# A change to a kernel

A Trainium2 kernel in raw Bass. Each change is traced through the code before it is run; then its result is given, and at the end why.

## The inputs

From the reference program:

~~~python
kernel_name = 'mk_macaron_d1_jaxref_r8_5af665'
~~~

The reference program's inputs, by name, type and shape:

~~~text
L0_attn_x: float32 [4, 512, 128]
L0_attn_Wq: float32 [128, 128]
L0_attn_bq: float32 [128]
L0_attn_Wk: float32 [128, 128]
L0_attn_bk: float32 [128]
L0_attn_Wv: float32 [128, 128]
L0_attn_bv: float32 [128]
L0_attn_Wp: float32 [128, 128]
L0_attn_bp: float32 [128]
L0_attn_Wo: float32 [128, 128]
L0_attn_bo: float32 [128]
L0_attn_u: float32 [1, 16, 1, 8]
L0_attn_v: float32 [1, 16, 1, 8]
L0_ffn_ln1_g: float32 [128]
L0_ffn_ln1_b: float32 [128]
L0_ffn_w1: float32 [512, 128]
L0_ffn_b1: float32 [512]
L0_ffn_ln2_g: float32 [512]
L0_ffn_ln2_b: float32 [512]
L0_ffn_w2: float32 [128, 512]
L0_ffn_b2: float32 [128]
~~~

## The kernel

This version passes the check below. Parts that the changes do not touch are left out, as marked.

~~~python
from contextlib import ExitStack
import numpy as np
import concourse.bass as bass
from concourse import mybir
F32 = mybir.dt.float32
F16 = mybir.dt.float16
U32 = mybir.dt.uint32
ALU = mybir.AluOpType
ACT = mybir.ActivationFunctionType
AX = mybir.AxisListType
B, S, D = 4, 512, 128
H, HP = 16, 8
HID = 512
NT = B * S // 128
HC = HID // 128
NI = 8
NQ = S // 4 // NI
NG = S // NI
KB = S // 32
EPS = 1e-5
SCALE = float(HP) ** -0.5
NP = NQ // 2
ZW = 2 * S - NI
ZB0 = S - NI + 2
STEPS = (27, 22)
TURN_STEPS = ({1: 1, 4: 2, 8: 3}, {0: 1, 3: 2, 6: 3})
XHAT1_STEPS = {12: 0, 16: 1, 19: 2, 22: 3}
TURN1_STEPS = {14: 0, 18: 1, 20: 2, 23: 3}
QK_STEPS = {17: 0, 20: 1, 22: 2, 24: 3}
QK_BANKS = ((0, 1), (0, 1), (4, 5), (0, 1))
VW = S + S // NI
V_GROUPS = 4 * B
V_EARLY = 6
LOADS_EVEN = 11
LOADS_ODD = 9
LOADS_POOL = 13
EARLY = 2 * HP
LOADS = 17
ZR = ZW - ZB0
def macaron_kernel(nc, ins, out):
    x_d, w12_d, vectors_d, rows_d, wqkv_d, wo_d, wp_emb_d, ident_d = ins
    qs_dram = nc.dram_tensor("qs_scratch", (D, 2, B, VW), F16, kind="Internal").ap()
    qc_dram = nc.dram_tensor("qc_scratch", (H, B, 2, HP, 2, S), F16, kind="Internal").ap()
    kc_dram = nc.dram_tensor("kc_scratch", (H, B, 2, HP, 2, S), F16, kind="Internal").ap()
    z_dram = nc.dram_tensor("z_scratch", (D, 2, 4, 2 * S), F16, kind="Internal").ap()
    at_dram = nc.dram_tensor("attn_scratch", (H, HP, 16, 128), F32, kind="Internal").ap()
    with ExitStack() as ctx:
        def sb(name, shape, dt=F32):
            return ctx.enter_context(nc.sbuf_tensor(name, shape, dt))
        def sem(name):
            return ctx.enter_context(nc.semaphore(name))
        x = sb("x", [128, NT, D])
        xT = sb("xT", [128, B * S])
        xh = sb("xh", [128, 4, D])
        ident = sb("ident", [128, 128])
        ones = sb("ones", [128, 128])
        w1T = sb("w1T", [128, HID], F16)
        w2c = sb("w2c", [128, HC, D + 1])
        mean16 = sb("mean16", [128, 1], F16)
        half_const = sb("half_const", [128, D])
        rows = sb("rows", [128, 2, D])
        wo_sb = sb("wo_sb", [128, D])
        vectors = sb("vectors", [128, 20])
        cols = sb("cols", [128, 32])
        minus_half = sb("minus_half", [128, 8])
        stat = sb("stat", [128, 4, 6])
        mv = sb("mv", [128, NT, 2])
        rs = sb("rs", [128, NT])
        gmean = sb("gmean", [128, NT])
        gvar = sb("gvar", [128, NT])
        grs = sb("grs", [128, NT])
        stage_q = sb("stage_q", [128, 2, B * NI, 2, NG], F16)
# ... lines 73 to 76 left out
        negmax = sb("negmax", [128, 8])
        rowsum = sb("rowsum", [128, H * NQ])
        pT = sb("pT", [128, 2, NQ, S])
        v_rep = sb("v_rep", [128, B * KB, D])
        v_diag = sb("v_diag", [128, 2, B * KB, 4, HP])
        sqsum = sb("sqsum", [128, 512])
        o_sb = sb("o_sb", [128, 2, 128])
        pairs = [ctx.enter_context(nc.psum_tensor(f"pair{i}", [128, 2, 512], F32)) for i in range(4)]
        ps = [pairs[i // 2][:, i % 2, :] for i in range(8)]
        pTf = pT[:, :, :, :].rearrange("p a q s -> p (a q s)")
        wq_sb, wk_sb, wv_sb, wp_sb = (pTf[:, 128 * n:128 * n + 128] for n in range(4))
        embT = pTf[:, 512:1024]
        wq_s = pTf[:, 2048:2176]
        w2g = pTf[:, 2176:2688].rearrange("p (c n) -> p c n", c=HC)
        w2b = pTf[:, 2688:3200].rearrange("p (c n) -> p c n", c=HC)
        pf = pTf[:, 3584:4096]
        half = pTf[:, 10240:14336].bitcast(F16).rearrange("p (a n) -> p a n", a=4)
        uh, ul, kh, kl = (half[:, n, :] for n in range(4))
        VQ = 2 * (14336 - 8192)
        vl = pTf[:, 8192:8192 + B * VW // 2].bitcast(F16).rearrange("p (b n) -> p b n", b=B)
        vh = pTf[:, 14336:14336 + B * VW // 2].bitcast(F16).rearrange("p (b n) -> p b n", b=B)
        k_full = pTf[:, 9344:9344 + S]
        zs = pTf[:, 10240:12288].bitcast(F16).rearrange("p (a n) -> p a n", a=4)
        w1_sb = pTf[:, 14336:14848].rearrange("p (c n) -> p c n", c=HC)
        w2_sb = pTf[:, 14848:15360]
        tern = pTf[:, 15360:16384].rearrange("p (a n) -> p a n", a=2)
        tmp_t = pTf[:, 4096:5120].rearrange("p (a n) -> p a n", a=2)
        vrf = v_rep[:, :, :].rearrange("p a n -> p (a n)")
        xT_high, xT_low = (vrf[:, n:n + 1024].bitcast(F16) for n in (0, 1024))
# ... lines 106 to 108 left out
        attnT = xT[:, :]
        rec = pTf[:, 2048:2304]
        rec_tokens = pTf[:, 2560:3584].rearrange("p (a n) -> p a n", a=2)
        recx = pTf[:, 4096:6144].rearrange("p (q h e) -> p q h e", q=NQ, h=H)
        g1c, lb1c, bqc, uc, vc, bkc, bpc = (vectors[:, n:n + 1] for n in range(7))
        g2c, lb2c, b1c = (vectors[:, n:n + HC] for n in (7, 11, 15))
# ... lines 115 to 121 left out
        minus_pivot = cols[:, 17:18]
        x_in = [sem(f"x_in{b}") for b in range(B)]
        w_in = sem("w_in")
        vectors_in = sem("vectors_in")
        rows_in = sem("rows_in")
        pos_weights_in = sem("pos_weights_in")
        ident_in = sem("ident_in")
        qkv_weights_in = sem("qkv_weights_in")
        wo_in = sem("wo_in")
        step_ready = sem("step_ready")
        half_step_ready = sem("half_step_ready")
        gelu_b1_ready = sem("gelu_b1_ready")
        pivot_summed = sem("pivot_summed")
        pivot_ready = sem("pivot_ready")
        wq_scaled = sem("wq_scaled")
        ones_set = sem("ones_set")
        wsum_ready = sem("wsum_ready")
        wtotal_ready = sem("wtotal_ready")
        dve_step = sem("dve_step")
# ... lines 141 to 163 left out
        v_mm = sem("v_mm")
# ... lines 165 to 170 left out
        v_copied = [sem("v_copied_even"), sem("v_copied_odd")]
# ... lines 172 to 186 left out
        probs_ready = sem("probs_ready")
        pT_ready = sem("pT_ready")
# ... lines 189 to 202 left out
        def x_made(eng, f, t):
            if f == 0:
                eng.wait_ge(x_in[t // 4], 16)
            elif f == 1:
                eng.wait_ge(ff[0]["x_new"], t + 1)
            else:
                eng.wait_ge(x_attn, t // 4 + 1)
        block = ctx.enter_context(nc.Block())
        def sums(m):
            g, c = divmod(m, HC)
            return (HC - 1) * g + max(c, 1)
        def moments(g):
            return pairs[1 + g % 2]
        def out_tile(t):
            return moments(t // 4)[:, t % 4 // 2, t % 2 * (D + 1):(t % 2 + 1) * (D + 1)]
        def v_bank(n):
            return 2 + n % 2 if n < V_EARLY else 2 + (n - V_EARLY) % 4
        def v_groups(step):
            early = [k + 1 for k in QK_STEPS if QK_STEPS[k] < B - 1]
            if step in early:
                return range(2 * early.index(step), 2 * early.index(step) + 2)
            return range(V_EARLY, V_GROUPS) if step - 1 in QK_STEPS else ()
        def score_pair(n):
            return pairs[(0, 1, 3)[n % 3]]
        def slot_before(h, n):
            return h * NP + (n - 2) if n >= 3 else h * NP + ((6, 7, 5)[n] + 1 - NP)
        def v_tiles(n):
            return v_rep[:, 4 * n:4 * n + 4, :].rearrange("p a n -> p (a n)")
        SQ0 = 2 * (D + 1) + 2
        def ln_bank(f, g):
            return 6 + g % 2
        def by_row(n, dst, src):
            if n == 0:
                return (dst.rearrange("p (j i g) -> p j i g", j=4, i=NI),
                        src.rearrange("p (j g i) -> p j i g", j=4, i=NI))
            return dst.rearrange("p (i g) -> p i g", i=NI), src.rearrange("p (g i) -> p i g", i=NI)
        def stage_content(eng, h, par, b, done):
            rows32 = qc_dram.rearrange("h b a p d n -> h b (a p d) n")[h][b]
            dst = stage_c[32 * b:32 * b + 32, par, :].rearrange("r (j b m) -> r j b m", j=4, b=B)[:, :, b]
            eng.dma_start(dst, rows32.rearrange("r (j m) -> r j m", j=4)).then_inc(done, 16)
        def stage_keys(eng, h, par, done):
            eng.dma_start(stage_k[:, par, :], kc_dram.rearrange("h b a p d n -> h (b a p d) n")[h]).then_inc(done, 16)
        def first_keys(eng, b, done):
            c = slice(b * S, (b + 1) * S)
            for a in range(2):
                r = 32 * b + 16 * a
                eng.dma_start(stage_k[r:r + 16, 0, :], rep_ap(half[0:HP, 2 + a, c], [(0, 2), (1, S)]))\
                    .then_inc(done, 16)
        def stage_queries(eng, h, par, done, rows_i=range(NI)):
            q_rows = qs_dram.rearrange("(h p) t b n -> h (p t) b n", p=HP)[h]
            for ii in rows_i:
                i = NI - 1 - ii
                dst = stage_q[16 * ii:16 * ii + 16, par, :, :, :].rearrange("r (b i) k g -> r b i (k g)", b=B)[:, :, i]
                eng.dma_start(dst, q_rows[:, :, i * NG:(i + 2) * NG]).then_inc(done, 16)
        def write_queries(eng, b, r, done):
            eng.dma_start(qs_dram[r, :, b, :], rep_ap(vl[r, b, :], [(VQ, 2), (1, VW)])).then_inc(done, 16)
        def write_content(eng, b, h0, h1, done):
            c = slice(b * S, (b + 1) * S)
            for a in range(2):
                eng.dma_start(qc_dram[h0:h1, b, a].rearrange("h p d n -> h (p d n)"), half[HP * h0:HP * h1, 0:2, c])\
                    .then_inc(done, 16)
        def write_keys(eng, b):
            c = slice(b * S, (b + 1) * S)
            for a in range(2):
                eng.dma_start(kc_dram[:, b, a].rearrange("h p d n -> h (p d n)"),
                              rep_ap(half[:, 2 + a, c], [(0, 2), (1, S)])).then_inc(k_out, 16)
        def rep_ap(view, dims):
            return bass.AP(view.tensor, view.offset, [list(view.ap[0])] + [list(d) for d in dims])
        @block.sync
        def _(sp):
            xv = x_d.rearrange("b (t p) d -> b p t d", p=128)
            for b in range(B):
                sp.dma_start(x[:, 4 * b:4 * b + 4, :], xv[b]).then_inc(x_in[b], 16)
            sp.dma_start(pTf[:, 384:1024], wp_emb_d).then_inc(pos_weights_in, 16)
            sp.dma_start(pTf[:, 0:384], wqkv_d).then_inc(qkv_weights_in, 16)
            sp.dma_start(wo_sb[:, :], wo_d).then_inc(wo_in, 16)
            sp.wait_ge(pos_split, 2)
            for t in range(2):
                sp.dma_start(z_dram[:, t, :, :], zs).then_inc(z_out, 16)
            def stage_pos(h, par):
                z_rows = z_dram.rearrange("(h p) t k n -> h (p t) k n", p=HP)[h]
                for low in range(2):
                    for kind, lo, at, n in ((low, 0, 0, S), (2 + low, ZB0, S, ZR)):
                        zr = z_rows[:, kind, :]
                        src = bass.AP(zr.tensor, zr.offset + lo, [[1, NI]] + [list(zr.ap[0])] + [[1, n]])
                        sp.dma_start(stage_z[:, par, low, at:at + n], src).then_inc(staged[par], 16)
# ... lines 289 to 322 left out
            def stage(h, par):
                stage_pos(h, par)
                for b in range(B):
                    stage_content(sp, h, par, b, staged[par])
                stage_keys(sp, h, par, staged[par])
                stage_queries(sp, h, par, staged[par])
            sp.wait_ge(scores_ready, NP)
            stage(2, 0)
            def send_o(h, par):
                sp.wait_ge(o_ready, h + 1)
                sp.dma_start(at_dram[h].rearrange("p j n -> j p n"),
                             o_sb[:, par, :]).then_inc(o_out[par], 16)
# ... lines 335 to 342 left out
            def read_o(h):
                sp.dma_start(attnT[HP * h:HP * h + HP, :], at_dram[h]).then_inc(attn_in, 16)
# ... lines 345 to 360 left out
        def _(pool):
# ... lines 362 to 369 left out
            nc.gpsimd.memset(v_diag[:, 0, :, :, :], 0.0).then_inc(v_diag_zero, 1)
            def ln_rstd(f, g, groups=1):
                s = ln[f]
                tiles = slice(4 * g, 4 * (g + groups))
                var, r = mv[:, tiles, 1], rs[:, tiles]
                pool.wait_ge(s["mean"], tiles.stop)
                m, a = (1.0, EPS) if f == 1 else (1 + EPS, EPS * EPS)
                nc.gpsimd.tensor_scalar(r, var, m, a, ALU.mult, ALU.add).then_inc(s["rstd0_"], groups)
                pool.wait_ge(s["rstd0_"], g + groups)
                nc.gpsimd.tensor_tensor(r, r, minus_half[:, 0:4 * groups], ALU.pow).then_inc(s["rstd"], groups)
            def ln_low(f, g):
                s = ln[f]
                c = slice(g * 512, (g + 1) * 512)
                pool.wait_ge(s["xT"], 2 * g + 2)
                nc.gpsimd.tensor_tensor(xT_low[:, c], xT[:, c], xT_high[:, c], ALU.subtract)\
                    .then_inc(s["xT_low"], 1)
            def ffn(f):
                s = ff[f]
                for n in range(STEPS[f]):
                    if n in TURN_STEPS[f] and (f == 0 or n):
                        ln_low(2 * f, TURN_STEPS[f][n])
                    if n in (1, 3) and f == 0:
                        ln_rstd(2 * f, (1, 3).index(n) + 2)
                    g = (n - 2) // 4
                    if n % 4 == 2 and g < B:
                        pool.wait_ge(ln[2 * f]["xhat"], 4 * g + 4)
                        if n == 2 and f == 0:
                            pool.wait_ge(const_ready, 1)
                        part = x[:, 4 * g:4 * g + 4, :]
                        nc.gpsimd.tensor_tensor(part, part, rep_ap(half_const[:, :], [(0, 4), (1, D)]), ALU.add)\
                            .then_inc(s["x_const"], 1)
                    g = (n - 8) // 4
                    if n % 4 == 0 and 0 <= g < B:
                        r, v = grs[:, 4 * g:4 * g + 4], gvar[:, 4 * g:4 * g + 4]
                        pool.wait_ge(s["gvar"], g + 1)
                        nc.gpsimd.tensor_scalar(r, v, 0.0, EPS, ALU.max, ALU.add).then_inc(s["gvar_eps"], 1)
                        pool.wait_ge(s["gvar_eps"], g + 1)
                        nc.gpsimd.tensor_tensor(r, r, minus_half[:, 0:4], ALU.pow).then_inc(s["grstd"], 1)
                    if f == 1:
                        continue
                    if n % 4 == 1 and 0 <= (n - 9) // 4 < B:
                        ln_rstd(1, (n - 9) // 4)
                    if n - 1 in QK_STEPS:
                        b = QK_STEPS[n - 1]
                        pool.wait_ge(q_split, 2 * b + 1)
                        nc.gpsimd.tensor_copy(vl[:, b, S:VW], vl[:, b, 1:NG + 1]).then_inc(v_extended, 1)
                        nc.gpsimd.tensor_copy(vh[:, b, S:VW], vh[:, b, 1:NG + 1]).then_inc(v_extended, 1)
                        if b < B - 1:
                            c = slice(b * S, (b + 1) * S)
                            pool.wait_ge(k_high, 2 * b + 2)
                            nc.gpsimd.tensor_tensor(kl[:, c], k_full, kh[:, c], ALU.subtract).then_inc(k_split, 1)
                        if b < B - 1:
                            pool.wait_ge(k_split, b + 1)
                            first_keys(pool, b, staged_pool)
                    if n in (22, 24, 26):
                        b = (22, 24, 26).index(n)
                        pool.wait_ge(u_out[b], 32)
                        stage_content(pool, 0, 0, b, staged_pool)
            ln_rstd(0, 0)
            ln_low(0, 0)
            ln_rstd(0, 1)
            ffn(0)
            pool.wait_ge(stage_zero, 6)
# ... lines 433 to 435 left out
            def spread_v(h, par):
                for quad in range(4):
                    q = slice(32 * quad, 32 * quad + 32)
                    pool.wait_ge(v_diag_ready, h * 4 + quad)
                    nc.gpsimd.tensor_copy(v_diag[q, par, :, quad, :],
                                          v_rep[q, :, bass.ds(h * HP, HP)]).then_inc(v_diag_ready, 1)
            nc.gpsimd.memset(v_diag[:, 1, :, :, :], 0.0).then_inc(v_diag_zero, 1)
            pool.wait_ge(v_diag_zero, 2)
            for par in range(2):
                pool.wait_ge(v_copied[par], V_GROUPS // 2)
            spread_v(0, 0)
            pool.wait_ge(q_out, 16 * B)
# ... lines 448 to 475 left out
        def _(act):
            act.dma_start(pTf[:, 14336:15360], w12_d).then_inc(w_in, 16)
            act.dma_start(ident[:, :], ident_d).then_inc(ident_in, 16)
            act.dma_start(vectors[:, :], vectors_d).then_inc(vectors_in, 16)
            act.dma_start(rows[:, :, :].rearrange("p a n -> p (a n)"),
                          bass.AP(rows_d.tensor, rows_d.offset, [[0, 128], [1, 2 * D]])).then_inc(rows_in, 16)
            def ln_evac(f, g):
                s = ln[f]
                act.wait_ge(s["turned"], 4 * g + 4)
                c = slice(g * 512, (g + 1) * 512)
                src = ps[ln_bank(f, g)]
                if f == 1:
                    nc.scalar.activation(xT[:, c], src, ACT.Copy).then_inc(s["xT"], 1)
                else:
                    nc.scalar.activation(xT_high[:, c], src, ACT.Identity, scale=g1c, bias=lb1c)\
                        .then_inc(s["xT"], 1)
                    nc.scalar.activation(xT[:, c], src, ACT.Identity, scale=g1c, bias=lb1c)\
                        .then_inc(s["xT"], 1)
            def q_high_halves(b):
                if b == 0:
                    act.wait_ge(bias_cols_ready, 2)
                    act.wait_ge(z_out, 16 * 2)
                act.wait_ge(q_mm, b + 1)
                for n, (hi, bias) in enumerate(((vh[:, b, 0:S], qvc), (uh[:, b * S:(b + 1) * S], quc))):
                    dst, src = by_row(1 - n, hi, ps[QK_BANKS[b][0]])
                    nc.scalar.activation(dst, src, ACT.Identity, bias=bias).then_inc(q_high, 1)
            def k_high_half(b):
                act.wait_ge(k_mm, b + 1)
                nc.scalar.activation(kh[:, b * S:(b + 1) * S], ps[QK_BANKS[b][1]], ACT.Identity, bias=bkc).then_inc(k_high, 1)
                if b < B - 1:
                    if b:
                        act.wait_ge(k_split, b)
                    nc.scalar.activation(k_full, ps[QK_BANKS[b][1]], ACT.Identity, bias=bkc).then_inc(k_high, 1)
            def ffn(f):
                s = ff[f]
                for n in range(STEPS[f]):
                    g, c = divmod(n, HC)
                    if n < NT:
                        act.wait_ge(s["hid"], n + 1)
                        if g >= 2:
                            act.wait_ge(s["ffn"], 4 * (g - 1))
                        nc.scalar.activation(ge[:, n % 8, :], ps[n % 2], ACT.Gelu, scale=wstep[:, 0:1],
                                             bias=b1c[:, c:c + 1]).then_inc(s["gelu"], 1)
                    if n in TURN_STEPS[f]:
                        ln_evac(2 * f, TURN_STEPS[f][n])
                    m = n - 1
                    if 0 <= m < NT:
                        act.wait_ge(s["gelu"], m + 1)
                        if m == 0 and f == 0:
                            act.wait_ge(pivot_ready, 1)
                        if m >= 3:
                            act.wait_ge(s["sq_summed"], sums(m - 3))
                        nc.scalar.activation(sq[:, m % 3, :], ge[:, m % 8, :], ACT.Square,
                                             bias=minus_pivot).then_inc(s["squared"], 1)
                    if f == 1:
                        continue
                    if n == 5:
                        act.wait_ge(pos_mm, 1)
                        nc.scalar.activation(pf, ps[5], ACT.Identity, bias=bpc).then_inc(pos_f, 1)
                    if n in TURN1_STEPS:
                        ln_evac(1, TURN1_STEPS[n])
                    if n - 1 in QK_STEPS:
                        q_high_halves(QK_STEPS[n - 1])
                        k_high_half(QK_STEPS[n - 1])
                    for m in v_groups(n - 1):
                        if m % 2 == 0:
                            act.wait_ge(v_mm, m + 1)
                            nc.scalar.activation(v_tiles(m), ps[v_bank(m)], ACT.Copy).then_inc(v_copied[0], 1)
            act.wait_ge(vectors_in, 16)
            nc.scalar.activation(gelu_b1, b1c, ACT.Gelu).then_inc(gelu_b1_ready, 1)
            ln_evac(0, 0)
            act.wait_ge(tern_turned, 1)
            nc.scalar.activation(w1T[:, :], ps[0], ACT.Copy).then_inc(w1_ready, 1)
            ffn(0)
            def exp_tile(h, q):
                if q % 2 == 0:
                    act.wait_ge(max_ready, h * NP + (q // 2 + 1))
                    if not (isinstance(h, int) and h * NQ + q < 6):
                        act.wait_ge(pT_ready, slot_before(h, q // 2))
                nc.scalar.activation(probs[:, q % 6, :], score_pair(q // 2)[:, q % 2, :], ACT.Exp,
                                     bias=negmax[:, q % 8:q % 8 + 1],
                                     accum_out=rowsum[:, bass.ds(h * NQ + q, 1)]).then_inc(probs_ready, 1)
            def take_o(h, par, pair):
                act.wait_ge(av_ready, h + 1)
                if not (isinstance(h, int) and h < 2):
                    act.wait_ge(o_out[par], pair * 16)
                nc.scalar.activation(o_sb[:, par, :], ps[4 + par][:, 0:128], ACT.Copy).then_inc(o_ready, 1)
            for h in range(2):
                for q in range(NQ):
                    exp_tile(h, q)
            for h in range(2, 4):
                for q in range(NQ):
                    exp_tile(h, q)
                    if q == 3:
                        take_o(h - 2, h % 2, 0)
            with act.Fori(0, (H - 4) // 2) as it:
                for k in range(2):
                    for q in range(NQ):
                        exp_tile(it * 2 + (4 + k), q)
                        if q == 3:
                            take_o(it * 2 + (2 + k), k, it + 1)
# ... lines 577 to 579 left out
            for b in (1, 3):
                for n in range(4):
                    act.wait_ge(rec_turned, n + 1)
                    nc.scalar.activation(
                        rec_tokens[:, b // 2, :].rearrange("p (j q i) -> p q j i", j=4, q=NQ)[:, 4 * n:4 * n + 4],
                        ps[n].rearrange("p (q j b i) -> p b q j i", q=4, j=4, b=B)[:, b],
                        ACT.Copy).then_inc(rec_out, 1)
            ln_evac(2, 0)
            ffn(1)
        @block.vector
        def _(dve):
            steps = [0]
            def chain(ins):
                ins.then_inc(dve_step, 1)
                steps[0] += 1
                dve.wait_ge(dve_step, steps[0])
            def ln_stats(f, g):
                s = ln[f]
                for t in range(4 * g, 4 * g + 4):
                    x_made(dve, f, t)
                    if t == 4 * g and (g or f):
                        dve.wait_ge(ln[f if g else f - 1]["mean"], 4 * g if g else NT)
                    nc.vector.bn_stats(stat[:, t % 4, :], x[:, t, :]).then_inc(s["stat"], 1)
                for t in range(4 * g, 4 * g + 4):
                    dve.wait_ge(s["stat"], t + 1)
                    nc.vector.bn_aggr(mv[:, t, :], stat[:, t % 4, :]).then_inc(s["mean"], 1)
            def ln_xhat(f, t):
                s = ln[f]
                dve.wait_ge(s["rstd"], t // 4 + 1)
                if t >= 4:
                    dve.wait_ge(s["turned"], t - 3)
                nc.vector.tensor_scalar(xh[:, t % 4, :], x[:, t, :], mv[:, t, 0:1], rs[:, t:t + 1],
                                        ALU.subtract, ALU.mult).then_inc(s["xhat"], 1)
            def ln_xhats(f, g):
                for t in range(4 * g, 4 * g + 4):
                    ln_xhat(f, t)
            def ternary(n, w):
                sc = wscale[:, n:n + 1]
                nc.vector.tensor_scalar(tmp_t[:, 0, :], w, sc, 0.5, ALU.mult, ALU.is_gt)
                chain(nc.vector.tensor_scalar(tmp_t[:, 1, :], w, sc, -0.5, ALU.mult, ALU.is_lt))
                nc.vector.tensor_tensor(tern[:, n, :], tmp_t[:, 0, :], tmp_t[:, 1, :], ALU.subtract)\
                    .then_inc(tern_ready, 1)
                dve.wait_ge(tern_ready, n + 1)
# ... lines 623 to 640 left out
            dve.wait_ge(step_ready, 1)
            nc.vector.tensor_scalar(half_step, wstep[:, 1:2], 0.5, None, ALU.mult).then_inc(half_step_ready, 1)
            ln_xhats(0, 1)
            dve.wait_ge(pivot_summed, 1)
            chain(nc.vector.tensor_reduce(pivot_sum, ps[5][:, 0:HC], AX.X, ALU.add, negate=True))
            nc.vector.tensor_scalar(minus_pivot, pivot_sum, 1.0 / HID, None, ALU.mult).then_inc(pivot_ready, 1)
            dve.wait_ge(vectors_in, 16)
            dve.wait_ge(tern_turned, 2)
# ... lines 649 to 654 left out
            def centre_w2():
                dve.wait_ge(w2g_ready, 1)
                dve.wait_ge(w2_summed, 1)
                nc.vector.scalar_tensor_tensor(w2c[:, :, 0:D], rep_ap(ps[4][:, 0:D], [(0, HC), (1, D)]),
                                               -1.0 / HID, w2g, ALU.mult, ALU.add).then_inc(w2_ready, 1)
                dve.wait_ge(rows_in, 16)
                dve.wait_ge(const_summed, 1)
                nc.vector.scalar_tensor_tensor(half_const[:, :], b2_row, 0.5, ps[2][:, 0:D],
                                               ALU.mult, ALU.add).then_inc(const_ready, 1)
            def split_positions():
                dve.wait_ge(pos_f, 1)
                dve.wait_ge(zs_zero, 1)
                chain(nc.vector.tensor_copy(zs[:, 0, 0:S], pf))
                nc.vector.tensor_copy(zs[:, 2, S + 1:2 * S], zs[:, 0, 0:S - 1]).then_inc(pos_split, 1)
                chain(nc.vector.tensor_tensor(zs[:, 1, 0:S], pf, zs[:, 0, 0:S], ALU.subtract))
                nc.vector.tensor_copy(zs[:, 3, S + 1:2 * S], zs[:, 1, 0:S - 1]).then_inc(pos_split, 1)
            def query_biases():
                for dst, src in ((quc, uc), (qvc, vc)):
                    chain(nc.vector.tensor_tensor(dst, bqc, src, ALU.add))
                    nc.vector.tensor_scalar(dst, dst, SCALE, None, ALU.mult).then_inc(bias_cols_ready, 1)
                dve.wait_ge(qkv_weights_in, 16)
                nc.vector.tensor_scalar(wq_s, wq_sb, SCALE, None, ALU.mult).then_inc(wq_scaled, 1)
            def add_attention(b):
                dve.wait_ge(wo_mm, b + 1)
                dve.wait_ge(x_bo, B)
                nc.vector.tensor_tensor(x[:, 4 * b:4 * b + 4, :], x[:, 4 * b:4 * b + 4, :],
                                        ps[4 + b % 2].rearrange("p (t n) -> p t n", t=4), ALU.add)\
                    .then_inc(x_attn, 1)
            def ffn(f):
                s = ff[f]
                for n in range(STEPS[f]):
                    g = (n - 8) // 4
                    if n % 4 == 0 and 0 <= g < B:
                        cols4 = slice(4 * g, 4 * g + 4)
                        dve.wait_ge(s["ffn"], 4 * g + 4)
                        dve.wait_ge(s["sq_mean"], g + 1)
                        mean = moments(g)[:, :, 0:2 * (D + 1)].rearrange("p a (t n) -> p a t n", t=2)[:, :, :, D]
                        nc.vector.tensor_scalar(gmean[:, cols4].rearrange("p (a t) -> p a t", a=2), mean,
                                                minus_pivot, None, ALU.add).then_inc(s["gmean"], 1)
                        dve.wait_ge(s["gmean"], g + 1)
                        nc.vector.tensor_tensor(gmean[:, cols4], gmean[:, cols4], gmean[:, cols4], ALU.mult)\
                            .then_inc(s["gmean_sq"], 1)
# ... lines 697 to 700 left out
                    g, c = divmod(m, HC)
                    if 0 <= m < NT and c:
                        dve.wait_ge(s["squared"], m + 1)
                        if m > 1:
                            dve.wait_ge(s["sq_summed"], sums(m) - 1)
                        if c == 1 and g:
                            dve.wait_ge(s["sq_split"], 2 * g)
                        nc.vector.tensor_tensor(sqsum[:, :], sq[:, (m - 1) % 3, :] if c == 1 else sqsum[:, :], sq[:, m % 3, :],
                                                ALU.add).then_inc(s["sq_summed"], 1)
                    if 0 <= m < NT and c == HC - 1:
                        dve.wait_ge(s["sq_summed"], sums(m))
                        if g:
                            dve.wait_ge(s["sq_mean"], g)
                        nc.vector.tensor_copy(sq_high, sqsum[:, :]).then_inc(s["sq_split"], 1)
                        dve.wait_ge(s["sq_split"], 2 * g + 1)
                        nc.vector.tensor_tensor(sq_low, sqsum[:, :], sq_high, ALU.subtract).then_inc(s["sq_split"], 1)
                    g = (n - 9) // 4
                    if n % 4 == 1 and 0 <= g < B:
                        dve.wait_ge(s["grstd"], g + 1)
                        dve.wait_ge(s["x_const"], g + 1)
                        for t in range(4 * g, 4 * g + 4):
                            nc.vector.scalar_tensor_tensor(x[:, t, :], out_tile(t)[:, 0:D], grs[:, t:t + 1],
                                                           x[:, t, :], ALU.mult, ALU.add).then_inc(s["x_new"], 1)
                    if f == 1:
                        continue
                    if n in (3, 5):
                        ln_xhats(0, (n + 1) // 2)
                    if n == 3:
                        ln_stats(0, 3)
                    if n == 6:
                        split_positions()
                    if n == 7:
                        query_biases()
                    if n % 4 == 1 and 0 <= (n - 9) // 4 < B:
                        ln_stats(1, (n - 9) // 4)
                    if n in XHAT1_STEPS:
                        ln_xhats(1, XHAT1_STEPS[n])
                    if n - 1 in QK_STEPS:
                        q_low_halves(QK_STEPS[n - 1])
                        if QK_STEPS[n - 1] == B - 1:
                            k_low_half(B - 1)
                    for m in v_groups(n - 1):
                        if m % 2:
                            dve.wait_ge(v_mm, m + 1)
                            nc.vector.tensor_copy(v_tiles(m), ps[v_bank(m)]).then_inc(v_copied[1], 1)
            def q_low_halves(b):
                c = slice(b * S, (b + 1) * S)
                dve.wait_ge(q_high, 2 * b + 2)
                for n, (hi, lo, bias) in enumerate(((vh[:, b, 0:S], vl[:, b, 0:S], qvc), (uh[:, c], ul[:, c], quc))):
                    dst, src = by_row(1 - n, lo, ps[QK_BANKS[b][0]])
                    high = by_row(1 - n, hi, ps[QK_BANKS[b][0]])[0]
                    for j in range(4 if n else 1):
                        part = (slice(None), j) if n else (slice(None),)
                        ins = nc.vector.scalar_tensor_tensor(dst[part], src[part], bias, high[part],
                                                             ALU.add, ALU.subtract)
                    ins.then_inc(q_split, 1)
            def k_low_half(b):
                c = slice(b * S, (b + 1) * S)
                dve.wait_ge(k_high, 2 * b + 1)
                nc.vector.scalar_tensor_tensor(kl[:, c], ps[QK_BANKS[b][1]], bkc, kh[:, c], ALU.add, ALU.subtract)\
                    .then_inc(k_split_last, 1)
# ... lines 762 to 766 left out
            def row_max(h, n):
                dve.wait_ge(scores_ready, h * NP + (n + 1))
                nc.vector.tensor_reduce(negmax[:, 2 * n % 8:2 * n % 8 + 2], score_pair(n)[:, :, :], AX.X,
                                        ALU.max, negate=True).then_inc(max_ready, 1)
            def turn(h, par, n):
                dve.wait_ge(probs_ready, h * NQ + (2 * n + 2))
                if n == 0 and isinstance(h, int) and h == 1:
                    for b in range(B):
                        dve.wait_ge(u_out[b], 32)
                    dve.wait_ge(k_out, 32 * B)
                    dve.wait_ge(q_out, 16 * B)
                if n == 0 and not (isinstance(h, int) and h < 2):
                    dve.wait_ge(av_ready, h - 1)
                nc.vector.transpose(pT[:, par, 2 * n:2 * n + 2, :].rearrange("p a s -> p (a s)"),
                                    probs[:, 2 * n % 6:2 * n % 6 + 2, :].rearrange("p a s -> p (a s)"))\
                    .then_inc(pT_ready, 1)
            def head(h, par, first=False):
                for n in range(NP):
                    row_max(h, n)
                    if n >= 1:
                        turn(h, par, n - 1)
                    elif not first:
                        turn(h - 1, 1 - par, NP - 1)
# ... lines 790 to 806 left out
            def scale_attention(b):
                for n in range(4):
                    dve.wait_ge(rec_turned, n + 1)
                    r = ps[n].rearrange("p (q j b i) -> p b q j i", q=4, j=4, b=B)[:, b]
                    a = av[:, b, 4 * n:4 * n + 4]
                    ins = nc.vector.tensor_tensor(a, a, r, ALU.mult)
                ins.then_inc(attn_scaled, 1)
# ... lines 814 to 824 left out
        def _(pe):
# ... lines 826 to 829 left out
            def turn_weights(n, bank):
                pe.wait_ge(tern_ready, n + 1)
                for c in range(HC):
                    ins = nc.tensor.transpose(bank[:, c * 128:(c + 1) * 128],
                                              tern[:, n, c * 128:(c + 1) * 128], ident[:, :])
                ins.then_inc(tern_turned, 1)
            def ln_turn(f, t):
                s = ln[f]
                g = t // 4
                pe.wait_ge(s["xhat"], t + 1)
                if g >= 2:
                    pe.wait_ge(s["xT"], (g - 1) * (1 if f == 1 else 2))
                elif f == 1:
                    pe.wait_ge(ln[0]["xT"], 2 * B)
                nc.tensor.transpose(ps[ln_bank(f, g)][:, (t % 4) * 128:(t % 4 + 1) * 128], xh[:, t % 4, :],
                                    ident[:, :]).then_inc(s["turned"], 1)
            def mean_squares(s, g):
                pe.wait_ge(s["sq_split"], 2 * g + 2)
                for t in range(4):
                    k = slice(t * 128, (t + 1) * 128)
                    o = moments(g)[:, 0, SQ0 + t:SQ0 + t + 1]
                    mm(o, sq_high[:, k], mean16[:, :], start=True, stop=False)
                    ins = mm(o, sq_low[:, k], mean16[:, :], start=False, stop=True)
                ins.then_inc(s["sq_mean"], 1)
            def ffn(f):
                s = ff[f]
                for n in range(STEPS[f]):
# ... lines 857 to 896 left out
                    if n == 3:
                        pe.wait_ge(pos_weights_in, 16)
                        pe.wait_ge(pivot_ready, 1)
                        mm(ps[5], wp_sb, embT, start=True, stop=True).then_inc(pos_mm, 1)
                    if n == 2:
                        for bank, src, ready, done in ((4, w2g, w2g_ready, w2_summed),
# ... lines 903 to 908 left out
                    if n in TURN1_STEPS:
                        for t in range(4):
                            ln_turn(1, 4 * TURN1_STEPS[n] + t)
                    if n in QK_STEPS:
                        q_product(QK_STEPS[n])
                        k_product(QK_STEPS[n])
                    for m in v_groups(n):
                        v_product(m)
            def q_product(b):
                pe.wait_ge(ln[1]["xT"], b + 1)
                if b == 0:
                    pe.wait_ge(wq_scaled, 1)
                    pe.wait_ge(qkv_weights_in, 16)
                    pe.wait_ge(ff[0]["gelu"], NT)
                elif b == 2:
                    pe.wait_ge(ff[0]["x_new"], NT)
                else:
                    pe.wait_ge(q_split, 2 * ((b + 1) // 2))
                mm(ps[QK_BANKS[b][0]], wq_s, xT[:, b * S:(b + 1) * S], start=True, stop=True).then_inc(q_mm, 1)
            def k_product(b):
                if b % 2:
                    pe.wait_ge(k_split, (b + 1) // 2)
                mm(ps[QK_BANKS[b][1]], wk_sb, xT[:, b * S:(b + 1) * S], start=True, stop=True).then_inc(k_mm, 1)
            def v_product(m):
                b, t = divmod(m, 4)
                if m == 0:
                    pe.wait_ge(ff[0]["x_new"], 3 * 4)
                elif m == V_EARLY:
                    pe.wait_ge(ff[0]["x_new"], NT)
                if m in (V_EARLY + 2, V_EARLY + 3):
                    pe.wait_ge(q_split, 2 * 3)
                    pe.wait_ge(k_split, 3)
                elif m >= V_EARLY + 4:
                    pe.wait_ge(v_copied[m % 2], m // 2 - 1)
                elif m >= 2:
                    pe.wait_ge(v_copied[m % 2], m // 2)
                for kq in range(4):
                    tokens = xT[:, b * S + 128 * t + 32 * kq:b * S + 128 * t + 32 * kq + 32]
                    for j in range(4):
                        ins = mm(ps[v_bank(m)][32 * j:32 * j + 32, kq * D:(kq + 1) * D], tokens, wv_sb,
                                 start=True, stop=True, skip_group_check=True)
                ins.then_inc(v_mm, 1)
            pe.wait_ge(ident_in, 16)
            for t in range(4):
                ln_turn(0, t)
            turn_weights(0, ps[0])
            pe.wait_ge(gelu_b1_ready, 1)
            mm(ps[5][:, 0:HC], ones[:, :], gelu_b1, start=True, stop=True).then_inc(pivot_summed, 1)
            pe.wait_ge(w1_ready, 1)
            ffn(0)
            pe.wait_ge(wo_in, 16)
            pe.wait_ge(vectors_in, 16)
            mm(ps[6][:, 0:D], rep_ap(bvc, [(0, D)]), wo_sb[:, :], start=True, stop=True).then_inc(bv_mm, 1)
            for par in range(2):
                pe.wait_ge(v_copied[par], V_GROUPS // 2)
            pe.wait_ge(bo_ready, 1)
            def scores(h, par, q):
                if not (isinstance(h, int) and h * NQ + q < 6):
                    pe.wait_ge(probs_ready, slot_before(h, q // 2) * 2 + (q % 2 - 1))
                bank = score_pair(q // 2)[:, q % 2, :]
                all_rows = stage_c[:, par, :].rearrange("k (m g) -> k m g", g=NQ)[:, :, q]
                for j in range(4):
                    mm(bank[32 * j:32 * j + 32, :], all_rows[:, 32 * j:32 * j + 32], stage_k[:, par, :],
                       start=True, stop=False, skip_group_check=True)
                for low in range(2):
                    for j in range(4):
                        a0 = 128 * j + NI * q
                        n = a0 + NI
                        m0 = S - NI - a0
                        mm(bank[32 * j:32 * j + 32, 0:n], stage_q[:, par, :, 0, j * NQ + q],
                           stage_z[:, par, low, m0:m0 + n], start=False, stop=False, skip_group_check=True)
                    for j in range(4):
                        a0 = 128 * j + NI * q
                        n = S - a0 - 2
                        ins = mm(bank[32 * j:32 * j + 32, a0 + 2:S], stage_q[:, par, :, 1, j * NQ + q],
                                 stage_z[:, par, low, S:S + n], start=False, stop=low == 1, skip_group_check=True)
                if q % 2:
                    ins.then_inc(scores_ready, 1)
            def values(h, par, kb, q0=0, q1=NQ):
                if kb == 0:
                    pe.wait_ge(pT_ready, h * NP + q1 // 2)
                    pe.wait_ge(v_diag_ready, (h + 1) * 4)
                    if not (isinstance(h, int) and h < 2):
                        pe.wait_ge(o_ready, h - 1)
                for b in range(B):
                    mov = pT[:, par, q0:q1, 32 * kb + NI * b:32 * kb + NI * (b + 1)]
                    ins = mm(ps[4 + par][32 * b:32 * b + 32, NI * q0:NI * q1],
                             v_diag[:, par, b * KB + kb, :, :].rearrange("p j e -> p (j e)"), mov,
                             start=(kb == 0), stop=(kb == KB - 1), skip_group_check=True)
                if kb == KB - 1 and q1 == NQ:
                    ins.then_inc(av_ready, 1)
            LAG = 6
            def head(h, par, staged_count, first=False):
                pe.wait_ge(staged[par], staged_count)
                for q in range(NQ):
                    scores(h, par, q)
                    if not first and q >= LAG:
                        values(h - 1, 1 - par, q - LAG)
                if not first:
                    for kb in range(NQ - LAG, KB):
                        values(h - 1, 1 - par, kb)
            pe.wait_ge(staged_pool, 16 * LOADS_POOL)
            head(0, 0, 16 * LOADS_EVEN, True)
            pe.wait_ge(staged_second, 16 * NI)
            head(1, 1, 16 * LOADS_ODD)
            head(2, 0, 16 * (LOADS + LOADS_EVEN))
            with pe.Fori(0, (H - 4) // 2) as it:
                for k in range(2):
                    head(it * 2 + (3 + k), 1 - k,
                         (it + (1 + k)) * (16 * LOADS) + 16 * (LOADS_EVEN if k else LOADS_ODD))
            head(H - 1, 1, 16 * ((H // 2 - 1) * LOADS + LOADS_ODD))
            for kb in range(KB):
                values(H - 1, 1, kb, 0, NQ // 2)
            for kb in range(KB):
                values(H - 1, 1, kb, NQ // 2, NQ)
            pe.wait_ge(recx_ready, 1)
            for n in range(4):
# ... lines 1026 to 1046 left out
def kernel(**inputs):
# ... lines 1048 to 1071 left out
    for name, value in laid_out:
        value = np.ascontiguousarray(value)
        arrays[f"in_{name}"] = value
        args.append(nc.dram_tensor(f"in_{name}", value.shape, mybir.dt.from_np(value.dtype),
                                   kind="ExternalInput").ap())
    out = nc.dram_tensor("out_0", (B, S, D), F32, kind="ExternalOutput").ap()
# ... lines 1078 to 1081 left out
~~~

## The check

Each version is built for the chip and then run in the instruction-level simulator with its race detector on. The run must end, and the outputs must be finite and agree with the reference within bounds. A version can fail by a data race, a semaphore race, a deadlock, NaN or inf, wrong values, a read of memory that it has not written, or a refusal by the build. The simulator fills memory that was never written with NaN and refuses most reads of bytes that still belong to an earlier tile.

## Change 1, to the kernel above

~~~diff
--- before.py
+++ after.py
@@ -25,12 +25,17 @@
 STEPS = (27, 22)
 TURN_STEPS = ({1: 1, 4: 2, 8: 3}, {0: 1, 3: 2, 6: 3})
 XHAT1_STEPS = {12: 0, 16: 1, 19: 2, 22: 3}
+MOMENT_STEPS = ({8: 0, 12: 1, 16: 2, 18: 3}, {8: 0, 12: 1, 16: 2, 20: 3})
+X_STEPS = ({9: 0, 13: 1, 17: 2, 19: 3}, {9: 0, 13: 1, 17: 2, 21: 3})
 TURN1_STEPS = {14: 0, 18: 1, 20: 2, 23: 3}
 QK_STEPS = {17: 0, 20: 1, 22: 2, 24: 3}
 QK_BANKS = ((0, 1), (0, 1), (4, 5), (0, 1))
 VW = S + S // NI
 V_GROUPS = 4 * B
-V_EARLY = 6
+V_STEPS = {20: (0, 2), 22: (2, 4), 24: (4, 12)}
+V_EARLY = 4
+V_HEAD = 12
+V_TILES = {8: 12, 10: 13, 12: 14, 14: 15}
 LOADS_EVEN = 11
 LOADS_ODD = 9
 LOADS_POOL = 13
@@ -60,6 +65,7 @@
         half_const = sb("half_const", [128, D])
         rows = sb("rows", [128, 2, D])
         wo_sb = sb("wo_sb", [128, D])
+        wv = sb("wv", [128, D])
         vectors = sb("vectors", [128, 20])
         cols = sb("cols", [128, 32])
         minus_half = sb("minus_half", [128, 8])
@@ -84,7 +90,8 @@
         pairs = [ctx.enter_context(nc.psum_tensor(f"pair{i}", [128, 2, 512], F32)) for i in range(4)]
         ps = [pairs[i // 2][:, i % 2, :] for i in range(8)]
         pTf = pT[:, :, :, :].rearrange("p a q s -> p (a q s)")
-        wq_sb, wk_sb, wv_sb, wp_sb = (pTf[:, 128 * n:128 * n + 128] for n in range(4))
+        wq_sb, wk_sb, wp_sb = (pTf[:, 128 * n:128 * n + 128] for n in (0, 1, 3))
+        wv_sb = wv[:, :]
         embT = pTf[:, 512:1024]
         wq_s = pTf[:, 2048:2176]
         w2g = pTf[:, 2176:2688].rearrange("p (c n) -> p c n", c=HC)
@@ -128,6 +135,7 @@
         ident_in = sem("ident_in")
         qkv_weights_in = sem("qkv_weights_in")
         wo_in = sem("wo_in")
+        v_weights_in = sem("v_weights_in")
         step_ready = sem("step_ready")
         half_step_ready = sem("half_step_ready")
         gelu_b1_ready = sem("gelu_b1_ready")
@@ -216,12 +224,11 @@
         def out_tile(t):
             return moments(t // 4)[:, t % 4 // 2, t % 2 * (D + 1):(t % 2 + 1) * (D + 1)]
         def v_bank(n):
+            if n >= V_HEAD:
+                return 4 + n % 2
             return 2 + n % 2 if n < V_EARLY else 2 + (n - V_EARLY) % 4
         def v_groups(step):
-            early = [k + 1 for k in QK_STEPS if QK_STEPS[k] < B - 1]
-            if step in early:
-                return range(2 * early.index(step), 2 * early.index(step) + 2)
-            return range(V_EARLY, V_GROUPS) if step - 1 in QK_STEPS else ()
+            return range(*V_STEPS.get(step, (0, 0)))
         def score_pair(n):
             return pairs[(0, 1, 3)[n % 3]]
         def slot_before(h, n):
@@ -274,7 +281,8 @@
             for b in range(B):
                 sp.dma_start(x[:, 4 * b:4 * b + 4, :], xv[b]).then_inc(x_in[b], 16)
             sp.dma_start(pTf[:, 384:1024], wp_emb_d).then_inc(pos_weights_in, 16)
-            sp.dma_start(pTf[:, 0:384], wqkv_d).then_inc(qkv_weights_in, 16)
+            sp.dma_start(pTf[:, 0:256], wqkv_d[:, 0:2 * D]).then_inc(qkv_weights_in, 16)
+            sp.dma_start(wv_sb, wqkv_d[:, 2 * D:]).then_inc(v_weights_in, 16)
             sp.dma_start(wo_sb[:, :], wo_d).then_inc(wo_in, 16)
             sp.wait_ge(pos_split, 2)
             for t in range(2):
@@ -398,8 +406,8 @@
                         part = x[:, 4 * g:4 * g + 4, :]
                         nc.gpsimd.tensor_tensor(part, part, rep_ap(half_const[:, :], [(0, 4), (1, D)]), ALU.add)\
                             .then_inc(s["x_const"], 1)
-                    g = (n - 8) // 4
-                    if n % 4 == 0 and 0 <= g < B:
+                    g = MOMENT_STEPS[f].get(n)
+                    if g is not None:
                         r, v = grs[:, 4 * g:4 * g + 4], gvar[:, 4 * g:4 * g + 4]
                         pool.wait_ge(s["gvar"], g + 1)
                         nc.gpsimd.tensor_scalar(r, v, 0.0, EPS, ALU.max, ALU.add).then_inc(s["gvar_eps"], 1)
@@ -407,8 +415,8 @@
                         nc.gpsimd.tensor_tensor(r, r, minus_half[:, 0:4], ALU.pow).then_inc(s["grstd"], 1)
                     if f == 1:
                         continue
-                    if n % 4 == 1 and 0 <= (n - 9) // 4 < B:
-                        ln_rstd(1, (n - 9) // 4)
+                    if n in X_STEPS[f]:
+                        ln_rstd(1, X_STEPS[f][n])
                     if n - 1 in QK_STEPS:
                         b = QK_STEPS[n - 1]
                         pool.wait_ge(q_split, 2 * b + 1)
@@ -506,6 +514,9 @@
                     if b:
                         act.wait_ge(k_split, b)
                     nc.scalar.activation(k_full, ps[QK_BANKS[b][1]], ACT.Identity, bias=bkc).then_inc(k_high, 1)
+            def copy_values(m):
+                act.wait_ge(v_mm, m + 1)
+                nc.scalar.activation(v_tiles(m), ps[v_bank(m)], ACT.Copy).then_inc(v_copied[m % 2], 1)
             def ffn(f):
                 s = ff[f]
                 for n in range(STEPS[f]):
@@ -532,15 +543,14 @@
                     if n == 5:
                         act.wait_ge(pos_mm, 1)
                         nc.scalar.activation(pf, ps[5], ACT.Identity, bias=bpc).then_inc(pos_f, 1)
-                    if n in TURN1_STEPS:
-                        ln_evac(1, TURN1_STEPS[n])
                     if n - 1 in QK_STEPS:
                         q_high_halves(QK_STEPS[n - 1])
                         k_high_half(QK_STEPS[n - 1])
                     for m in v_groups(n - 1):
-                        if m % 2 == 0:
-                            act.wait_ge(v_mm, m + 1)
-                            nc.scalar.activation(v_tiles(m), ps[v_bank(m)], ACT.Copy).then_inc(v_copied[0], 1)
+                        if m % 2 == 0 or m < V_EARLY:
+                            copy_values(m)
+                    if n in TURN1_STEPS:
+                        ln_evac(1, TURN1_STEPS[n])
             act.wait_ge(vectors_in, 16)
             nc.scalar.activation(gelu_b1, b1c, ACT.Gelu).then_inc(gelu_b1_ready, 1)
             ln_evac(0, 0)
@@ -560,9 +570,12 @@
                 if not (isinstance(h, int) and h < 2):
                     act.wait_ge(o_out[par], pair * 16)
                 nc.scalar.activation(o_sb[:, par, :], ps[4 + par][:, 0:128], ACT.Copy).then_inc(o_ready, 1)
-            for h in range(2):
-                for q in range(NQ):
-                    exp_tile(h, q)
+            for q in range(NQ):
+                exp_tile(0, q)
+                if q - 1 in V_TILES:
+                    copy_values(V_TILES[q - 1])
+            for q in range(NQ):
+                exp_tile(1, q)
             for h in range(2, 4):
                 for q in range(NQ):
                     exp_tile(h, q)
@@ -683,8 +696,8 @@
             def ffn(f):
                 s = ff[f]
                 for n in range(STEPS[f]):
-                    g = (n - 8) // 4
-                    if n % 4 == 0 and 0 <= g < B:
+                    g = MOMENT_STEPS[f].get(n)
+                    if g is not None:
                         cols4 = slice(4 * g, 4 * g + 4)
                         dve.wait_ge(s["ffn"], 4 * g + 4)
                         dve.wait_ge(s["sq_mean"], g + 1)
@@ -714,8 +727,8 @@
                         nc.vector.tensor_copy(sq_high, sqsum[:, :]).then_inc(s["sq_split"], 1)
                         dve.wait_ge(s["sq_split"], 2 * g + 1)
                         nc.vector.tensor_tensor(sq_low, sqsum[:, :], sq_high, ALU.subtract).then_inc(s["sq_split"], 1)
-                    g = (n - 9) // 4
-                    if n % 4 == 1 and 0 <= g < B:
+                    g = X_STEPS[f].get(n)
+                    if g is not None:
                         dve.wait_ge(s["grstd"], g + 1)
                         dve.wait_ge(s["x_const"], g + 1)
                         for t in range(4 * g, 4 * g + 4):
@@ -731,8 +744,8 @@
                         split_positions()
                     if n == 7:
                         query_biases()
-                    if n % 4 == 1 and 0 <= (n - 9) // 4 < B:
-                        ln_stats(1, (n - 9) // 4)
+                    if n in X_STEPS[f]:
+                        ln_stats(1, X_STEPS[f][n])
                     if n in XHAT1_STEPS:
                         ln_xhats(1, XHAT1_STEPS[n])
                     if n - 1 in QK_STEPS:
@@ -740,7 +753,7 @@
                         if QK_STEPS[n - 1] == B - 1:
                             k_low_half(B - 1)
                     for m in v_groups(n - 1):
-                        if m % 2:
+                        if m % 2 and m >= V_EARLY:
                             dve.wait_ge(v_mm, m + 1)
                             nc.vector.tensor_copy(v_tiles(m), ps[v_bank(m)]).then_inc(v_copied[1], 1)
             def q_low_halves(b):
@@ -932,13 +945,14 @@
             def v_product(m):
                 b, t = divmod(m, 4)
                 if m == 0:
+                    pe.wait_ge(v_weights_in, 16)
                     pe.wait_ge(ff[0]["x_new"], 3 * 4)
                 elif m == V_EARLY:
                     pe.wait_ge(ff[0]["x_new"], NT)
                 if m in (V_EARLY + 2, V_EARLY + 3):
                     pe.wait_ge(q_split, 2 * 3)
                     pe.wait_ge(k_split, 3)
-                elif m >= V_EARLY + 4:
+                elif V_EARLY + 4 <= m < V_HEAD:
                     pe.wait_ge(v_copied[m % 2], m // 2 - 1)
                 elif m >= 2:
                     pe.wait_ge(v_copied[m % 2], m // 2)
@@ -960,7 +974,7 @@
             pe.wait_ge(vectors_in, 16)
             mm(ps[6][:, 0:D], rep_ap(bvc, [(0, D)]), wo_sb[:, :], start=True, stop=True).then_inc(bv_mm, 1)
             for par in range(2):
-                pe.wait_ge(v_copied[par], V_GROUPS // 2)
+                pe.wait_ge(v_copied[par], V_HEAD // 2)
             pe.wait_ge(bo_ready, 1)
             def scores(h, par, q):
                 if not (isinstance(h, int) and h * NQ + q < 6):
@@ -1002,6 +1016,8 @@
                 pe.wait_ge(staged[par], staged_count)
                 for q in range(NQ):
                     scores(h, par, q)
+                    if first and q in V_TILES:
+                        v_product(V_TILES[q])
                     if not first and q >= LAG:
                         values(h - 1, 1 - par, q - LAG)
                 if not first:
~~~

### Trace

1. The hunks in order.
- Constants: MOMENT_STEPS and X_STEPS bring group 3 of ffn(0) from steps 20/21 to 18/19. V_STEPS, V_EARLY=4, V_HEAD=12 and V_TILES reschedule the V tiles.
- New SBUF tensor `wv` [128,128] F32 replaces pTf[:,256:384]; new semaphore v_weights_in.
- v_bank: tiles 12..15 use banks 4/5. v_groups becomes a table.
- SP: the qkv load is split in two.
- Pool: moment and rstd steps come from the tables.
- ACT: copy_values; ln_evac(1,·) goes after the Q/K halves and V copies; tiles 0..3 are all copied on ACT; tiles 12..15 are copied inside head 0's exponentials.
- DVE: same step tables; odd copies only for m >= 4.
- PE: v_weights_in wait, bounds in v_product, wait of V_HEAD//2 before head 0, products 12..15 after scores 8, 10, 12, 14.

2. Weights. `sp.dma_start(wv_sb, wqkv_d[:, 2 * D:])` moves [128,128] F32 into `wv`, and the other load fills pTf 0:256. Readers of wq_sb/wk_sb still wait for qkv_weights_in 16. The only printed reader of wv_sb is v_product, whose m==0 branch waits v_weights_in 16; later products follow on PE. Can head 0's turns clobber the weights? They write pT, and `wv` lies outside pT, so products 12..15 read intact bytes. Growth is 512 B per partition; the printed tensors plus the staging and probs buffers inferred from their uses come to roughly 186 KiB, well under 208 KiB.

3. Group 3 moments at DVE step 18. Needed: ffn 16 and sq_mean 4. Hidden products run for n < 16, and ACT squares m = n-1, so m=15 at step 16. DVE's own m assignment is among the left-out lines (697-700). If it is n-1 or n-2, sq_split 8 comes by step 17, before the step 18 wait. An offset of n-3 would place it after that wait; the printed lines do not show this. The place of mean_squares on PE is also left out. Could PE be blocked ahead of it? PE step 17 needs ln[1] xT 1 (ACT 14); step 18 turns group 1, needing xhat from DVE 16; step 19 needs nothing printed from DVE 18. Even a mean_squares at PE step 20, ahead of the turns, closes no cycle.

4. Pool step 18: x_const for group 3 was done at step 14 ((14-2)//4=3). It waits gvar 4 (DVE 18), then gives grstd 4, then waits q_split 1 from DVE 18's later q_low_halves(0). DVE reaches that without grstd 4, which it needs only at step 19. Pool step 19 ln_rstd(1,3) waits ln[1] mean 16, from ln_stats(1,3) at DVE 19, after x_new 16. DVE 19 then takes xhats of group 2: rstd 3 came from Pool 17 and turned 5..8 from PE 18. DVE 22: rstd 4 from Pool 19, turned 9..12 from PE 20. No cycle there.

5. ACT reorder. Step 18: q_high_halves(0) needs q_mm 1 (PE 17), k_high_half(0), then ln_evac(1,1) on turned 8 (PE 18). Step 21: Q/K 1 needs k_split 1 (Pool 18), then tiles 0 and 1. Step 23: Q/K 2 needs k_split 2 (Pool 21), tiles 2 and 3 need v_mm 4 (PE 22), then ln_evac(1,3) on turned 16 (PE 23). Does PE 22 need ACT 23? It needs xT 3 (ACT 20) and v_copied 1 on each parity (ACT 21). It does not.

6. V banks and counts, by hand.
- m=0,1 (PE 20): banks 2/3, whose last user is moments(2); x_new 12 releases them.
- m=2,3: v_copied >= 1 on their parity.
- m=4 (PE 24): bank 2, x_new 16, v_copied[0] >= 2, so tile 2 is out. m=5: v_copied[1] >= 2.
- m=6,7: banks 4/5, last holding Q/K of b=2. `q_split, 2 * 3` and `k_split, 3` cover their readers; x_new 16 covers moments(3).
- m=8: bank 2, count 3 = tiles 0,2,4. m=9: 3 = tiles 1,3,5. m=10, 11: count 4 includes tiles 6 and 7.
- m=12: bank 4 after tile 10, count 6. m=13: bank 5 after 11, count 6. m=14, 15: count 7 includes 12 and 13.
Each bank is released by its last reader before being written, so no PSUM collision (the Trainium skill's PSUM page names bank × quadrant as the hazard).

7. v_copied[1] now has two incrementers: ACT for 1, 3, 13, 15 and DVE for 5, 7, 9, 11. Can the wrong one satisfy a wait? DVE's copy of 5 needs v_mm 6, issued after PE waited v_copied[1] >= 2, so ACT's two precede it. ACT's copy of 13 needs v_mm 14, issued after PE waited >= 6. Each wait has exactly one possible set of increments.

8. SBUF overlap. xT_high is vrf 0:1024 (tiles 0,1) and xT_low 1024:2048 (tiles 2,3). Their PE readers finished before v_mm 1, because PE matmuls complete in program order. ge and sq are defined in left-out lines; tiles 4 and up are written only after x_new 16, when ffn(0)'s PE and DVE uses have passed.

9. Head 0. PE waits v_copied >= 6, met by tiles 0..11 copied at step 25. Scores use banks 0..3, 6 and 7, so 4/5 are free. Product 14 after scores 12 waits for the copy of 12, which ACT makes after exp_tile(0,9); that needs scores up to 9 only. Product 15 waits for the copy of 13, after exp_tile(0,11). ACT copies 14 after q=13 and 15 after q=15, inside the loop of 16. The exponentials' pT_ready waits depend on DVE turns, not on V.

10. xT for b=3 must survive until product 15. The first printed overwriter is read_o into attnT, fed by o_ready after av_ready, and PE issues values(0) after product 15. Values(0) writes bank 4: it waits v_diag_ready 4, and Pool's spread_v(0,0) waits v_copied 8 on both parities, so tiles 14 and 15 are drained first.

11. Does Pool's full wait, `v_copied[par], V_GROUPS // 2`, sit ahead of something head 0 needs? PE waits `staged_pool, 16 * LOADS_POOL`, 13 loads. Printed are 6 first_keys and 3 contents; four more are in left-out lines. If those followed the wait, head 0 would hang. Lines 433-435 lie before it and have room for them; write_queries takes a row slice and its own semaphore, so head 0 rows can be ready early. Head 1's queries count on staged_second, after head 0, so a late Pool delays them and, through spread_v(0,0), values(0), not head 0's scores. Nothing printed closes a cycle.

12. Weighing: every printed bank, count and copy agrees. The riskiest access is product 12..15 in banks 4/5 with `wv` and xT read during head 0, closed by the v_copied counts, the separate `wv`, and Pool's wait of 8 before v_diag. The residual risk is a hang through the unseen Pool loads or DVE's square offset. The forecast is a pass.

Verdict before the run: it passes the check (chance of passing: 80 in 100).

### Result

The version passed the check.

## Why change 1 passed

A near version failed with a data race:

~~~text
RaceCondition: Single-core race (core 0)
READ(pT) without proper synchronization with prior op WRITE(pT) which is DVE instruction #204, but this READ is only synchronized with DVE instructions through #203.
Prior Instruction I-1893 : DVE StreamTranspose wait:S[probs_ready]>=2 out=[dt.float32@pT_set:[[16384, 128], [1, 1024]]] in=[dt.float32@probs_set:[[3072, 128], [1, 1024]]]  update:S[pT_ready]++1
[cut]
~~~

From that version to this one:

~~~diff
--- before.py
+++ after.py
@@ -66,4 +66,5 @@
         rows = sb("rows", [128, 2, D])
         wo_sb = sb("wo_sb", [128, D])
+        wv = sb("wv", [128, D])
         vectors = sb("vectors", [128, 20])
         cols = sb("cols", [128, 32])
@@ -90,5 +91,6 @@
         ps = [pairs[i // 2][:, i % 2, :] for i in range(8)]
         pTf = pT[:, :, :, :].rearrange("p a q s -> p (a q s)")
-        wq_sb, wk_sb, wv_sb, wp_sb = (pTf[:, 128 * n:128 * n + 128] for n in range(4))
+        wq_sb, wk_sb, wp_sb = (pTf[:, 128 * n:128 * n + 128] for n in (0, 1, 3))
+        wv_sb = wv[:, :]
         embT = pTf[:, 512:1024]
         wq_s = pTf[:, 2048:2176]
@@ -134,4 +136,5 @@
         qkv_weights_in = sem("qkv_weights_in")
         wo_in = sem("wo_in")
+        v_weights_in = sem("v_weights_in")
         step_ready = sem("step_ready")
         half_step_ready = sem("half_step_ready")
@@ -279,5 +282,6 @@
                 sp.dma_start(x[:, 4 * b:4 * b + 4, :], xv[b]).then_inc(x_in[b], 16)
             sp.dma_start(pTf[:, 384:1024], wp_emb_d).then_inc(pos_weights_in, 16)
-            sp.dma_start(pTf[:, 0:384], wqkv_d).then_inc(qkv_weights_in, 16)
+            sp.dma_start(pTf[:, 0:256], wqkv_d[:, 0:2 * D]).then_inc(qkv_weights_in, 16)
+            sp.dma_start(wv_sb, wqkv_d[:, 2 * D:]).then_inc(v_weights_in, 16)
             sp.dma_start(wo_sb[:, :], wo_d).then_inc(wo_in, 16)
             sp.wait_ge(pos_split, 2)
@@ -942,4 +946,5 @@
                 b, t = divmod(m, 4)
                 if m == 0:
+                    pe.wait_ge(v_weights_in, 16)
                     pe.wait_ge(ff[0]["x_new"], 3 * 4)
                 elif m == V_EARLY:
~~~

The place most easily broken is the weight operand of `v_product` for tiles 12 to 15. `if first and q in V_TILES:` issues them inside head 0, while DVE is already filling `pT`. The first `turn` of head 0 waits `probs_ready` 2 and writes `pT[:, 0, 0:2, :]`, which is `pTf` 0:1024.

In the near version `wv_sb` was `pTf` 256:384, inside that write. The message names a StreamTranspose with `wait:S[probs_ready]>=2`, 1024 elements per partition, and a READ of `pT` not ordered after it. The reader is not named; it is likely the PE matmul of `v_product(12)`, issued after `scores(0, 0, 8)`. That score waits only `probs_ready` 3, which does not cover the transpose. A wait on the transpose would only have made the product read probabilities as weights (not run).

`wv = sb("wv", [128, D])` with `wv_sb = wv[:, :]`, filled by `sp.dma_start(wv_sb, wqkv_d[:, 2 * D:])`, moves the operand out of `pT`. In the kernel before the change all tiles were copied before head 0: PE waited `V_GROUPS // 2` on both parities, so the same address was safe.

The deciding rule, from the code and message: bytes still to be read must not lie among the bytes that another engine refills, unless the refill is ordered after the read.

On a chip. No chip run of this version is shown, and a pass in the simulator leaves that open.

The trace in hindsight. The forecast was right. Step 2 decided it, with head 0's turns against `wv`; steps 6, 7 and 9 close the banks and counts.

Step 2's "roughly 186 KiB" is close: the same tensors sum to about 191,700 bytes, 187 KiB. Step 9 is false in "tiles 0..11 copied at step 25": tiles 0, 1 are copied at step 21, tiles 2, 3 at 23, and only 4 to 11 at 25; the count of 6 stands.

Steps 3, 8 and 11 rested on left-out lines: DVE's offset and the place of `mean_squares`, the views `ge` and `sq`, and four Pool loads. The pass settles these doubts for the simulator.

To carry over. When a product is moved later, past the point where another engine begins refilling a shared buffer, check that each of its operands, weights included, lies outside the bytes being refilled, not only that its output bank is free.
